# A change to a kernel

A Trainium2 kernel in raw Bass for eight cores. Each change is traced through the code before it is run; then its result is given, and at the end why.

## The inputs

From the reference program:

~~~python
kernel_name = 'mk_adaln_d1_jaxref_1024_7e81a6'
def setup_inputs(seed: int = 0):
    np.random.seed(seed)
    _w = jnp.asarray
    def _L0_attn_setup():
        import jax, jax.numpy as jnp
        import numpy as np
        K_HEADS = 16
        key = jax.random.key(seed)
        k1, k2 = jax.random.split(key)
        z = jax.random.normal(k1, (2, 2048, 1024), dtype=jnp.float32)
        W_qkv = jax.random.normal(k2, (3072, 1024), dtype=jnp.float32) * (1.0 / np.sqrt(1024))
        return {'z': z, 'W_qkv': W_qkv}
    _L0_attn_in = _L0_attn_setup()
    def _L0_ffn_setup():
        import jax, jax.numpy as jnp
        import numpy as np
        HIDDEN = 1024
        INNER = 4096
        def _weight_quant(w):
            scale = 1.0 / jnp.clip(jnp.mean(jnp.abs(w)), 1e-05)
            wq = jnp.clip(jnp.round(w * scale), -1.0, 1.0) / scale
            return w + jax.lax.stop_gradient(wq - w)
        def _act_quant(x):
            scale = 127.0 / jnp.clip(jnp.max(jnp.abs(x), axis=-1, keepdims=True), 1e-05)
            xq = jnp.clip(jnp.round(x * scale), -128.0, 127.0) / scale
            return x + jax.lax.stop_gradient(xq - x)
        def _bitlinear(x, w):
            return jnp.einsum('bsi,oi->bso', _act_quant(x), _weight_quant(w))
        key = jax.random.key(seed)
        k0, k1, k2, k3 = jax.random.split(key, 4)
        x = jax.random.normal(k0, (4, 2048, HIDDEN), dtype=jnp.float32)
        w_gate = jax.random.normal(k1, (INNER, HIDDEN), dtype=jnp.float32) / np.sqrt(HIDDEN)
        w_up = jax.random.normal(k2, (INNER, HIDDEN), dtype=jnp.float32) / np.sqrt(HIDDEN)
        w_down = jax.random.normal(k3, (HIDDEN, INNER), dtype=jnp.float32) / np.sqrt(INNER)
        return {'x': x, 'w_gate': w_gate, 'w_up': w_up, 'w_down': w_down}
    _L0_ffn_in = _L0_ffn_setup()
    _L0_c = _w((lambda *s: np.random.randn(*s).astype(np.float32) * 0.05)(8, 1024))
    _L0_wmod = _w((lambda *s: np.random.randn(*s).astype(np.float32) * 0.05)(1024, 6 * 1024) * (1024 ** -0.5))
    _d = {
        "L0_attn_z": _L0_attn_in["z"],
        "L0_attn_W_qkv": _L0_attn_in["W_qkv"],
        "L0_ffn_w_gate": _L0_ffn_in["w_gate"],
        "L0_ffn_w_up": _L0_ffn_in["w_up"],
        "L0_ffn_w_down": _L0_ffn_in["w_down"],
        "L0_c": _L0_c,
        "L0_wmod": _L0_wmod,
    }
    _x0 = _d["L0_attn_z"]
    _d["L0_attn_z"] = jax.random.normal(jax.random.fold_in(jax.random.key(seed), 1), (8, 2048, 1024), dtype=_x0.dtype)
    del _x0
    return _d
~~~

## The kernel

This version passes the check below. Parts that the changes do not touch are left out, as marked.

~~~python
import numpy as np
import concourse.bass as bass
import concourse.mybir as mybir
from collections import defaultdict, deque, namedtuple
from concourse.bass_utils import run_bass_kernel_spmd
F32 = mybir.dt.float32
BF16 = mybir.dt.bfloat16
I32 = mybir.dt.int32
FP8 = mybir.dt.float8e4
AF = mybir.ActivationFunctionType
ALU = mybir.AluOpType
AX = mybir.AxisListType.X
D, T, NH, DH, NI = 1024, 2048, 16, 64, 4096
NP = NH // 2
NDB = D // 128
RND = 1.5 * 2.0 ** 23
EPS = 1e-5
ROOT = float(127 << 22)
TOP = 320.0
BANK_GAP = 3
NPT = 6
LAST = 32 * 16
ON_POOL = (1, 2, 3)
ON_ACT = (range(8), range(8), range(8), (1, 3, 4, 5, 7))
Job = namedtuple("Job", "kind a b c n cost bank use")
class Plan:
    def __init__(self):
        self.slots = []
        self.jobs = []
        self.jid = {}
        self.proj = defaultdict(list)
        self.av = defaultdict(list)
        self.rest = defaultdict(list)
        self.ln = defaultdict(list)
        self.qn = defaultdict(list)
        self.loads = defaultdict(list)
        self.parts = defaultdict(list)
        self.use = {}
        self.sqi = {}
        self.uses = [0] * 4
        self.piece = {}
        self.stg_uses = [0] * 4
        self.p1i = {}
        self.make()
    def bank(self, b):
        self.uses[b] += 1
        return b, self.uses[b]
    def job(self, kind, a, b, c, n, cost, bank):
        j = len(self.jobs)
        self.jobs.append(Job(kind, a, b, c, n, cost, *self.bank(bank)))
        self.jid[(kind, a, b, c)] = j
        if kind == "qk":
            self.sqi[(a, b, c)] = len(self.sqi)
        return j
    def make(self):
        order = [("qk", 0, 1, 0), ("v", 0, 0, 0), ("v", 0, 1, 0),
                 ("qk", 0, 1, 1), ("nm", 0, 1, 0), ("v", 0, 2, 0), ("v", 0, 3, 0),
                 ("qk", 0, 1, 2), ("nm", 0, 1, 1), ("v", 0, 4, 0), ("v", 0, 5, 0),
                 ("qk", 0, 1, 3), ("nm", 0, 1, 2), ("v", 0, 6, 0), ("nm", 0, 1, 3),
                 ("qk", 0, 0, 0), ("v", 0, 7, 0), ("nm", 0, 0, 0)]
        size = {"qk": (8, 1.0), "nm": (1, 1.0), "v": (16, 0.5), "sc": (1, 0.5)}
        ends = [0.0] * 4
        for j, o in enumerate(order):
            self.job(*o, *size[o[0]], j % 4)
            ends[j % 4] = 1e-3 * j
            self.proj[("P", (0, 0, 0, 1, 1, 1, 1, 2, 2, 2, 2, 3, 3, 3, 3, 3, 3, 3)[j])].append(
                (j, 0, self.jobs[j].n))
        ended = len(order)
        queue, st = deque(), {"cur": None, "at": 0, "due": 0.0, "ended": ended, "one": False,
                              "now": 0}
        scaled, meaned = set(), set()
        def put(kind, a, b, c, first=False):
            n, cost = size[kind]
            (queue.appendleft if first else queue.append)((kind, a, b, c, n, cost))
            st["due"] += n * cost
        def run(slot, budget):
            used = 0.0
            while used < budget:
                if st["cur"] is None:
                    if not queue:
                        return
                    if budget < 1e6 and st["now"] - min(ends[:2]) < BANK_GAP:
                        return
                    b = 1 if st["one"] or ends[1] < ends[0] else 0
                    st["cur"], st["at"] = self.job(*queue.popleft(), b), 0
                j = st["cur"]
                J = self.jobs[j]
                i0 = st["at"]
                while st["at"] < J.n and used < budget:
                    st["at"] += 1
                    used += J.cost
                    st["due"] -= J.cost
                self.proj[slot].append((j, i0, st["at"]))
                if st["at"] == J.n:
                    ends[J.bank] = st["now"] if budget < 1e6 else st["now"] + 1e-3 * st["ended"]
                    st["ended"] += 1
                    st["cur"] = None
                    if J.kind == "sc":
                        scaled.add(J.a)
        bg = deque()
        for m in range(2):
            bg.extend(("mean", m, k) for k in range(32))
        bg.append(("sum", 0, 0))
        bg.extend(("mod", 0, k) for k in range(24, 48))
        bg.append(("sum", 1, 0))
        for m in range(2):
            bg.extend(("tern", m, k) for k in range(32))
        bg.extend(("mean", 2, k) for k in range(32))
        bg.append(("sum", 2, 0))
        bg.extend(("tern", 2, k) for k in range(32))
        later = deque()
        rest = deque()
        held = [False] * 4
        bgs = {"under": 0, "credit": 0, "ahead": 7, "n": 0}
        def part(slot, kind, m, k):
            if kind == "scale":
                put("sc", m, 0, 0, True)
                return True
            if kind == "p1":
                if m not in scaled:
                    return False
                self.p1i[(m, k)] = len(self.p1i)
            if kind == "p2" and (m, k) not in self.p1i:
                return False
            if kind in ("mean", "p2"):
                held[self.piece[("mean" if kind == "mean" else "tern", m, k)][0]] = False
            self.parts[slot].append((kind, m, k))
            return True
        def tick(slot, step, start):
            for _ in range(len(later)):
                when, what, last = later.popleft()
                if when <= step and part(slot, *what):
                    bgs["under"] -= last
                else:
                    later.append((when, what, last))
            if start:
                bgs["credit"] += 1
                bgs["ahead"] = start
            if bgs["credit"] and bg and bgs["under"] < 4 and not held[bgs["n"] % 4]:
                bgs["credit"] -= 1
                bgs["under"] += 1
                kind, m, k = bg.popleft()
                if kind in ("mean", "tern"):
                    b = bgs["n"] % 4
                    bgs["n"] += 1
                    held[b] = True
                    self.stg_uses[b] += 1
                    self.piece[(kind, m, k)] = (b, self.stg_uses[b])
                if kind != "sum":
                    self.loads[slot].append((kind, m, k))
                ps = {"mean": ["mean"], "tern": ["p1", "p2"], "mod": ["mod"],
                      "sum": ["sum", "scale"] if m != 1 else ["sum", "vb", "scale"]}[kind]
                for i, p in enumerate(ps):
                    later.append((step + bgs["ahead"] + 3 * i, (p, m, k), i == len(ps) - 1))
        def queue_group(c, q):
            todo = [(c, 0, q + 1)] if q < 3 else []
            if c + 1 == NP:
                todo = [(c, 0, n) for n in ((1, 2), (3,), (), ())[q]]
            else:
                todo += [(c + 1, 1, n) for n in ((0,), (1,), (2, 3), ())[q]]
                todo += [(c + 1, 0, 0)] if q == 3 else []
            more = [((c + 1) // 2, 2 * q + u) for u in range(2)] if c % 2 and c + 1 < NP else []
            norm = None
            for t in todo:
                put("qk", *t)
                if norm:
                    put("nm", *norm)
                norm = t
            for i, t in enumerate(more):
                put("v", *t, 0)
                if norm and i == 0:
                    put("nm", *norm)
                    norm = None
            if norm:
                put("nm", *norm)
        side, qside, ready, x2 = deque(), deque(), set(), set()
        def ln_stage(slot):
            g, name = side.popleft()
            if name in ("stat0", "maxT", "spread"):
                self.use[(name, g)] = self.bank(0)
            if name == "scale3":
                ready.add(g)
            if name:
                self.ln[slot].append((g, name))
        def qn_stage(slot):
            g, name = qside.popleft()
            if name in ("maxT", "spread"):
                self.use[("q" + name, g)] = self.bank(1)
            if name:
                self.qn[slot].append((g, name))
        def norm2(g, wide):
            w = []
            if wide:
                a = ([["load"]] + [w] * (9 if g == 0 else 5) +
                     [["cast0"], ["cast1"], w, ["stat0", "cast2"], ["stat1", "cast3"], w, ["stat2"],
                      ["stat3"], w, ["var"], ["root"], ["recip"]] +
                     [["times%d" % j, "minus%d" % j] for j in range(4)] +
                     [["affine0", "affine1"], ["affine2", "affine3"], ["size0", "size1"],
                      ["larger1", "size2"], ["larger2", "size3"], ["larger3"], w, w, w, ["maxT"],
                      w, w, w, ["spread"], ["scale0", "scale1"], ["scale2", "scale3"]])
            else:
                a = [["load"], w, w, ["cast0"], ["cast1"], ["stat0", "cast2"], ["stat1", "cast3"],
                     ["stat2"], ["stat3"], ["var"], ["root"], ["recip"], ["times0"], ["minus0"],
                     ["affine0", "times1"], ["minus1"], ["affine1", "size0", "times2"], ["minus2"],
                     ["affine2", "size1", "times3"], ["minus3", "larger1"], ["affine3", "size2"],
                     ["size3", "larger2"], ["larger3"], w, ["maxT"], w, ["spread"],
                     ["scale0"], ["scale1"], ["scale2"], ["scale3"]]
            side.extend((g, names) for names in a)
        def ln_stages(slot):
            g, names = side.popleft()
            for name in names:
                side.appendleft((g, name))
                ln_stage(slot)
        def quant(g):
            qside.extend((g, n) for n in
                         ["comb", "", "maxT", "", "spread"] + ["q%d" % i for i in range(16)])
        avs = deque(range(LAST))
        step, began = 0, False
        while avs:
            s, slot = step, ("s", step)
            self.slots.append(slot)
            kt = s % 16
            if s < LAST:
                st["now"] = s
                if kt == 0:
                    run(("g", s), 1e9)
                    queue_group(s // 64, s // 16 % 4)
            while avs and (avs[0] // 16) * 16 + 4.3 + 0.92 * (avs[0] % 16) <= s and avs[0] <= s - 2:
                a = avs.popleft()
                self.av[slot].append(a)
                if a % 16 == 15:
                    rest.append(("divide", a // 16, s + 1))
            if s < LAST:
                run(slot, st["due"] / max(1, (12 if kt in (2, 3, 4) else 15) - kt))
            if rest and rest[0][2] <= s:
                what, g, _ = rest.popleft()
                self.rest[slot].append((what, g))
                if what == "divide":
                    rest.append(("add", g, s + 1))
                else:
                    x2.add(g)
            if s >= 29 * 16 and 28 in x2 and not queue and st["cur"] is None:
                if not began:
                    began = True
                    st["one"] = True
                    norm2(0, True)
                if side:
                    ln_stages(slot)
            tick(slot, s, 9 if s % 16 in ((0, 2, 4, 7, 9, 11, 13) if s < 470 else ()) else None)
            step += 1
        while rest:
            what, g, _ = rest.popleft()
            self.rest[("end",)].append((what, g))
            if what == "divide":
                rest.append(("add", g, 0))
        while side:
            ln_stages(("end",))
        hooks = [0]
        def hook_a(slot, rate):
            for _ in range(rate):
                if side:
                    ln_stages(slot)
            if qside:
                qn_stage(slot)
            if bg or later:
                hooks[0] += 3
                bgs["credit"] += 1
                tick(slot, step + hooks[0], 4 if bg else None)
                run(slot, 1e9)
        norm2(1, True)
        for i in range(16):
            hook_a(("A", 0, i), 3)
        while side:
            ln_stages(("pre", 1))
        quant(0)
        norm2(2, False)
        for i in range(16):
            hook_a(("A", 1, i), 1)
        self.extra = 0
        while bg or later:
            hook_a(("A", 1, 16 + self.extra), 1)
            self.extra += 1
        for g in range(1, 8):
            while qside:
                qn_stage(("preC", g))
            quant(g)
            if g + 2 < 8:
                norm2(g + 2, False)
            for i in range(16):
                if side:
                    ln_stages(("C", g - 1, i))
                if qside:
                    qn_stage(("C", g - 1, i))
            if g < 7:
                while g + 1 not in ready:
                    ln_stages(("pre", g + 1))
                for i in range(16):
                    hook_a(("A", g + 1, i), 1)
        while qside:
            qn_stage(("preC", 8))
class View:
    def __init__(self, eng):
        self.eng = eng
        self.seen = {}
    def wait_ge(self, sem, count):
        if self.seen.get(sem.name, 0) < count:
            self.eng.wait_ge(sem, count)
            self.seen[sem.name] = count
def build_nc():
    nc = bass.Bass("TRN2", target_bir_lowering=False)
    plan = Plan()
    def din(name, shape, dt=F32):
        return nc.dram_tensor(name, shape, dt, kind="ExternalInput").ap()
    x_d = din("x", [T, D])
    xT_d = din("xT", [D, T])
    c_d = din("c", [1, D])
    wmod_d = din("wmodT", [6 * D, D])
    wqk_d = din("wqk", [NP * 128, 2048])
    wv_d = din("wv", [4 * 128, 2048])
    wg_d = din("wg", [128, 32768])
    wu_d = din("wu", [128, 32768])
    wd_d = din("wd", [128, 32768])
    identf_d = din("identf", [128, 128])
    onesf_d = din("onesf", [128, 128])
    onesb_d = din("onesb", [128, 128], BF16)
    bswap_d = din("bswap", [128, 128], BF16)
    cst_d = din("cst", [128, 4])
    x2_d = nc.dram_tensor("x2d", [4 * NP * 128, 512], F32, kind="Internal").ap()
    td_d = nc.dram_tensor("td", [128, 32768], FP8, kind="Internal").ap()
    out_d = nc.dram_tensor("outT", [D, T], F32, kind="ExternalOutput").ap()
    base = -(-nc.sbuf_base // 32) * 32
    KB = 1024
    def at(name, kb, shape, dt):
        return nc.alloc_sbuf_tensor_at(name, shape, dt, offset=base + int(kb * KB))[:]
    ident = at("ident", 0, [128, 128], F32)
    onesf = at("ones_f", 0.5, [128, 128], F32)
    onesb = at("ones_b", 1, [128, 128], BF16)
    bswap = at("b_swap", 1.25, [128, 128], BF16)
    cst = at("cst_s", 1.5, [128, 4], F32)
    modv = at("modv", 1.53125, [128, 48], F32)
    avec = at("avec", 1.71875, [128, 8], F32)
    bvec = at("bvec", 1.75, [128, 8], F32)
    gav = at("gav", 1.78125, [128, 8], F32)
    gbv = at("gbv", 1.8125, [128, 8], F32)
    gtmp = at("gtmp", 1.84375, [128, 16], F32)
    bns = at("bns", 1.90625, [128, 4 * 12], F32)
    bnm = at("bnm", 2.09375, [128, 8], F32)
    rstd = at("rstd", 2.6875, [128, 48], F32)
    macc = at("macc", 206, [128, 96], F32)
    mstat = at("mstat", 2.34375, [128, 12], F32)
    nkm = at("nkm", 2.40625, [128, 16], F32)
    m1 = at("m1", 2.5625, [128, 16], F32)
    sc1 = at("sc1", 2.625, [128, 8], F32)
    sc2 = at("sc2", 2.65625, [128, 8], F32)
    o = 3
    tg = at("tg", o, [128, 32768], FP8)
    tu = at("tu", o + 32, [128, 32768], FP8)
    xin = [at("xin%d" % i, (o, o, 145, 173)[i // 4] + 16 * (i // 4 == 1) + 4 * (i % 4),
              [128, 1024], F32) for i in range(16)]
    wm = [at("wm%d" % i, o + 32 + 4 * i if i < 6 else 67 + 4 * (i - 6) if i < 14 else
             (189, 199)[i - 14], [128, 1024], F32) for i in range(16)]
    cB = at("cB", o + 56, [128, 1024], F32)
    mjunk = at("mjunk", o + 60, [128, 1024], F32)
    o = 67
    hA = at("hA", o, [128, NDB * T], BF16)
    o = 99
    Vt = [at("Vt%d" % i, o + 8 * i, [128, 32 * 128], BF16) for i in range(3)]
    Kz = [[at("Kz%d%d" % (i, h), o + 24 + 8 * i + 4 * h, [128, T], BF16) for h in range(2)]
          for i in range(2)]
    Qz = [[at("Qz%d%d" % (i, h), o + 40 + 2 * i + h, [128, 512], BF16) for h in range(2)]
          for i in range(3)]
    o = 145
    PT = [at("PT%d" % i, o + 2 * i, [128, 1024], BF16) for i in range(NPT)]
    Av = at("Av", 157, [128, 1024], F32)
    o = 161
    wqk = [at("wqk%d" % i, o + 4 * i, [128, 2048], BF16) for i in range(2)]
    wv = at("wv", o + 8, [128, 2048], BF16)
    o = 173
    stg = [at("stg%d" % i, o + 4 * i, [128, 1024], F32) for i in range(4)]
    o = 189
    Rt = at("Rt", o, [128, 512], F32)
    Dt = at("Dt", o + 2, [128, 1024], F32)
    xr = [at("xr%d" % i, o + 6 + 2 * i, [128, 512], F32) for i in range(2)]
    sqn = [at("sqn%d" % i, o + 10 + i, [128, 512], BF16) for i in range(2)]
    yrt = at("yrt", o + 12, [128, 512], F32)
    tdo = [at("tdo%d" % i, o + 14 + i, [128, 1024], FP8) for i in range(2)]
    Dc = at("Dc", o + 16, [128, 32], F32)
    o = 67
    x2n = at("x2n", o, [128, 2048], F32)
    lb = [at("lb%d" % i, o + 8 + i, [128, 512], BF16) for i in range(2)]
    lq = [at("lq%d" % i, o + 10 + i, [128, 512], BF16) for i in range(2)]
    la = [at("la%d" % i, o + 8 + 2 * i, [128, 512], F32) for i in range(2)]
    hq = [at("hq%d" % i, o + 12 + 4 * i, [128, 2048], BF16) for i in range(2)]
    lmu = at("lmu", o + 20, [128, 256], F32)
    lvr = at("lvr", o + 21, [128, 256], F32)
    lrs = at("lrs", o + 22, [128, 256], F32)
    alB = [at("alB%d" % i, o + 23 + i, [128, 256], F32) for i in range(2)]
    dg1 = at("dg1", o + 25, [128, 512], F32)
    lam = at("lam", o + 27, [128, 256], F32)
    s2B = at("s2B", o + 28, [128, 256], F32)
    gmB = [at("gmB%d" % i, o + 29 + i, [128, 256], F32) for i in range(2)]
    gup = [at("gup%d" % i, 99 + 32 * i, [128, 32 * 256], F32) for i in range(2)]
    gq = [at("gq%d" % i, 99 + 32 * i, [128, 16 * 1024], BF16) for i in range(2)]
    o = 163
    sg = [at("sg%d" % i, (o, o + 2, o + 35)[i], [128, 512], F32) for i in range(3)]
    o = 189
    vq = [at("vq%d" % i, o + 2 * i, [128, 512], F32) for i in range(2)]
    mab = at("mab", o + 4, [128, 512], F32)
    mab1 = at("mab1", o + 6, [128, 256], F32)
    dg2 = at("dg2", o + 7, [128, 512], F32)
    ot = [at("ot%d" % i, o + 11 + 2 * i, [128, 512], F32) for i in range(2)]
    o = 167
    dt8 = [at("dt8%d" % i, o + 4 * i, [128, 4096], FP8) for i in range(4)]
    xo = [at("xo%d" % i, o + 16 + 2 * i, [128, 512], F32) for i in range(3)]
    psS = nc.alloc_psum_tensor("psS", [128, 2048], F32)[:]
    psV = nc.alloc_psum_tensor("psV", [128, 1024], F32)[:]
    psA, psD = psV[:, 0:512], psV[:, 512:1024]
    psP = nc.alloc_psum_tensor("psP", [128, 1024], F32)[:]
    def bankS(i):
        return psS[:, i * 512:(i + 1) * 512]
    def bankP(i):
        if i > 1:
            return (psA, psD)[i - 2]
        return psP[:, i * 512:(i + 1) * 512]
    def bc3(ap2, rep):
        return ap2.unsqueeze(1).broadcast_to([128, rep, ap2.shape[1]])
    def half(hd):
        return slice(64 * hd, 64 * hd + 64)
    lo, hi = slice(0, 64), slice(64, 128)
    x3 = x2n.rearrange("p (c t) -> p c t", c=8)
    where = (la[0], la[1], dg1, la[1])
    sem = nc.alloc_semaphore
    d_const, d_const2, d_c = sem("d_const"), sem("d_const2"), sem("d_c")
    d_x = [sem("d_x%d" % i) for i in range(16)]
    d_wm = [sem("d_wm%d" % i) for i in range(16)]
    d_wqk = [sem("d_wqk%d" % i) for i in range(2)]
    d_wv = sem("d_wv")
    d_stg = [sem("d_stg%d" % i) for i in range(4)]
    d_td = [sem("d_td%d" % i) for i in range(2)]
    d_xr = [sem("d_xr%d" % i) for i in range(2)]
    d_x2 = [sem("d_x2_%d" % i) for i in range(2)]
    d_x2n = sem("d_x2n")
    d_dt = [sem("d_dt%d" % i) for i in range(4)]
    d_xo = [sem("d_xo%d" % i) for i in range(3)]
    d_out = [sem("d_out%d" % i) for i in range(3)]
    pe_turn, pe_proj, pe_score, pe_av = sem("pe_turn"), sem("pe_proj"), sem("pe_score"), sem("pe_av")
    pe_stat, pe_lnT, pe_lnS = sem("pe_stat"), sem("pe_lnT"), sem("pe_lnS")
    pe_gate, pe_up, pe_down = sem("pe_gate"), sem("pe_up"), sem("pe_down")
    pe_qT, pe_qS = sem("pe_qT"), sem("pe_qS")
# ... lines 450 to 469 left out
    def k_ready(c, n):
        J = jobs[jid[("qk", c, 1, n)]]
        return out[J.bank], J.use
    def v_ready(c, u):
        J = jobs[jid[("v", c // 2, u, 0)]]
        return out[J.bank], J.use
    def wm_slot(k):
        return k if k < 16 else k % 6
    def wm_count(k):
        return 16 * sum(wm_slot(i) == wm_slot(k) for i in range(k + 1))
    def wm_before(k):
        return max([i + 1 for i in range(k) if wm_slot(i) == wm_slot(k)], default=0)
    steps = plan.slots
    def tensor_program():
        pe, te = View(nc.tensor), nc.tensor
        def turn(n):
# ... lines 486 to 489 left out
            for db in range(8):
                b = db % 4
                if 8 * n + db >= 4:
# ... lines 493 to 495 left out
                    else:
                        pe.wait_ge(turn_v, sum(i not in ON_ACT[3] for i in range(p % 8)) + 1)
                for i in range(4):
                    t = n * 4 + i
# ... lines 500 to 502 left out
        def take(b, use):
            if use > 1:
                pe.wait_ge(out[b], use - 1)
        def proj(j, i0, i1):
            J = jobs[j]
# ... lines 508 to 523 left out
            elif J.kind == "v":
# ... lines 525 to 528 left out
                for i in range(i0, i1):
                    k, db = i // 8, i % 8
                    kt = 2 * u + k
                    ins = te.matmul(bank[:, k * 256:(k + 1) * 256],
                                    hA[:, db * T + kt * 128:db * T + (kt + 1) * 128],
                                    wv[:, db * 256:(db + 1) * 256],
                                    start=(db == 0), stop=(db == 7))
# ... lines 536 to 542 left out
        def scores(s):
            g, kt = s // 16, s % 16
            c, q = g // 4, g % 4
            b = s % 2
            if s >= 2:
                pe.wait_ge(act_exp, s - 1)
            pe.wait_ge(*k_ready(c, kt // 4))
            pe.wait_ge(q_done, 4 * c + q + 1)
            for hd in range(2):
                ins = te.matmul(bankS(2 * b + hd), Kz[c % 2][hd][:, kt * 128:(kt + 1) * 128],
                                Qz[g % 3][hd], start=True, stop=True)
            ins.then_inc(pe_score, 1)
        def weigh(a):
            g, kt = a // 16, a % 16
            c = g // 4
            if kt == 0:
                if g:
                    pe.wait_ge(av_out, g)
                pe.wait_ge(out[2], plan.uses[2])
                pe.wait_ge(out[3], plan.uses[3])
            pe.wait_ge(act_exp, a + 1)
            pe.wait_ge(*v_ready(c, kt // 2))
            for hd in range(2):
                vo = (kt * 2 + hd) * 128
                ins = te.matmul((psA, psD)[hd], Vt[c % 3][:, vo:vo + 128],
                                PT[a % NPT][:, hd * 512:(hd + 1) * 512],
                                start=(kt == 0), stop=(kt == 15))
            ins.then_inc(pe_av, 1)
        def norm2(g, stage):
            if stage[:4] == "stat":
                j = int(stage[4])
                b = j % 2
                bank = bankP(0)
                if j == 0:
                    take(*plan.use[("stat0", g)])
                pe.wait_ge(act_cast, 4 * g + j + 1)
                for k in range(2):
                    te.matmul(bank[:, 0:256], onesb, lb[b][:, k * 256:(k + 1) * 256],
                              start=(j == 0 and k == 0), stop=False)
                for k in range(2):
                    ins = te.matmul(bank[:, 256:512], onesb, lq[b][:, k * 256:(k + 1) * 256],
                                    start=False, stop=(j == 3 and k == 1))
                ins.then_inc(pe_stat, 1)
            elif stage == "maxT":
                take(*plan.use[("maxT", g)])
                pe.wait_ge(lam_done, g + 1)
                for k in range(2):
                    ins = te.transpose(bankP(0)[:, k * 128:(k + 1) * 128],
                                       lam[:, k * 128:(k + 1) * 128], ident)
                ins.then_inc(pe_lnT, 1)
            elif stage == "spread":
                take(*plan.use[("spread", g)])
                pe.wait_ge(dg_done, g + 1)
                for k in range(4):
                    ins = te.matmul(bankP(0)[:, k * 128:(k + 1) * 128], onesf,
                                    dg1[:, k * 128:(k + 1) * 128], start=True, stop=True)
                ins.then_inc(pe_lnS, 1)
# ... lines 600 to 614 left out
        def between(slot):
            for g, stage in plan.ln[slot]:
                norm2(g, stage)
            for g, stage in plan.qn[slot]:
                quant(g, stage)
            for piece in plan.proj[slot]:
                proj(*piece)
# ... lines 622 to 695 left out
        for slot in steps:
# ... lines 697 to 722 left out
    def scalar_program():
        act, se = View(nc.scalar), nc.scalar
        def spread_out(x):
            var4 = bass.AP(bnm.tensor, 1, [[8, 128], [2, 4]])
            act.wait_ge(x_var, x + 1)
            se.activation(rstd[:, 12 * x:12 * x + 4], var4, AF.Sqrt,
                          bias=cst[:, 0:1]).then_inc(x_sd, 1)
        def turned(n):
            for db in ON_ACT[n]:
                act.wait_ge(pe_turn, 8 * n + db + 1)
                act.wait_ge(avec_done, 1)
                se.activation(hA[:, db * T + n * 512:db * T + (n + 1) * 512], bankS(db % 4),
                              AF.Identity, scale=avec[:, db:db + 1],
                              bias=modv[:, db:db + 1]).then_inc(act_turn, 1)
        def squares(j):
            J = jobs[j]
            if J.kind == "qk":
                sq = plan.sqi[(J.a, J.b, J.c)]
                act.wait_ge(pe_proj, j + 1)
                if sq >= 2:
                    before = [k for k, i in plan.sqi.items() if i == sq - 2][0]
                    act.wait_ge(pe_proj, jid[("nm",) + before] + 1)
                se.activation(sqn[sq % 2], bankP(J.bank), AF.Square).then_inc(act_sq, 1)
        def squared(slot):
            for j, i0, i1 in plan.proj[slot]:
                if i1 == jobs[j].n:
                    squares(j)
        def norm2(g, stage):
            wide = g < 2
            j = int(stage[-1]) if stage[-1].isdigit() else 0
            if stage[:4] == "cast":
                b = j % 2
                act.wait_ge(d_x2n, 16 * (g + 1))
                if j >= 2:
                    act.wait_ge(pe_stat, 4 * g + j - 1)
                elif g:
                    act.wait_ge(lam_done, g)
                se.activation(lb[b], x2n[:, j * 512:(j + 1) * 512], AF.Copy)
                se.activation(lq[b], x2n[:, j * 512:(j + 1) * 512], AF.Square).then_inc(act_cast, 1)
            elif stage == "root":
                act.wait_ge(out[0], plan.use[("stat0", g)][1])
                se.activation(lvr, lvr, AF.Sqrt, bias=cst[:, 0:1]).then_inc(act_root, 1)
            elif stage[:6] == "affine" and not wide:
                act.wait_ge(cent, 4 * g + j + 1)
                act.wait_ge(vb_done, 1)
                for c in (2 * j, 2 * j + 1):
                    sl = x2n[:, c * 256:(c + 1) * 256]
                    ins = se.activation(sl, sl, AF.Identity, scale=bvec[:, c:c + 1],
                                        bias=modv[:, 24 + c:25 + c])
                ins.then_inc(aff, 1)
            elif stage[:4] == "size" and not wide:
                act.wait_ge(aff, 4 * g + j + 1)
                if j == 2:
                    act.wait_ge(pe_lnS, g)
                if j == 3:
                    act.wait_ge(ln_max, 3 * g + 1)
                se.activation(where[j], x2n[:, j * 512:(j + 1) * 512], AF.Abs).then_inc(siz, 1)
        def quant(g, stage):
            if stage[0] == "q":
                i = int(stage[1:])
                act.wait_ge(v_vq, 16 * g + i + 1)
                se.activation(vq[i % 2], vq[i % 2], AF.Identity, bias=cst[:, 1:2]).then_inc(act_off, 1)
                act.wait_ge(act_off, 16 * g + i + 1)
                se.activation(gq[g % 2][:, i * 1024:i * 1024 + 512], vq[i % 2], AF.Identity,
                              bias=cst[:, 2:3]).then_inc(act_gq, 1)
# ... lines 788 to 801 left out
        def gate_up(g):
            def size_of(i):
                act.wait_ge(v_gup, 16 * g + i + 1)
                se.activation(sg[i % 3], gup[g % 2][:, i * 512:(i + 1) * 512],
                              AF.Abs).then_inc(act_abs, 1)
            for i in range(16):
                act.wait_ge(v_ty, 16 * g + i + 1)
                se.activation(sg[i % 3], sg[i % 3], AF.Silu).then_inc(act_silu, 1)
                if i:
                    size_of(i - 1)
                between(("A", g, i))
            size_of(15)
# ... lines 814 to 834 left out
        for slot in steps:
# ... lines 836 to 864 left out
    def vector_program():
        dve, ve = View(nc.vector), nc.vector
        own = [0]
        def then(ins):
            ins.then_inc(own_v, 1)
            own[0] += 1
        def wait_own():
            dve.wait_ge(own_v, own[0])
        def mod_dot(k):
            dve.wait_ge(d_wm[wm_slot(k)], wm_count(k))
            dve.wait_ge(silu_c, 1)
            dve.wait_ge(mod_done, k)
            ve.scalar_tensor_tensor(mjunk, wm[wm_slot(k)], 1.0, cB, ALU.mult, ALU.mult,
                                    accum_out=modv[:, k:k + 1]).then_inc(mod_done, 1)
        def gate_vec(dst, col, done):
            src = modv[:, col:col + 8]
            tq, uq = gtmp[:, 0:8], gtmp[:, 8:16]
            dve.wait_ge(mod_done, col + 8)
            ve.tensor_scalar(tq, src, 0.25, None, ALU.max)
            ve.tensor_scalar(uq, src, -0.25, None, ALU.min)
            then(ve.tensor_scalar(dst, src, 0.0, None, ALU.is_ge))
            wait_own()
            then(ve.tensor_sub(tq, tq, uq))
# ... lines 888 to 910 left out
        def take_out(j):
            J = jobs[j]
# ... lines 913 to 927 left out
            elif J.kind == "nm":
                c, w, n = J.a, J.b, J.c
                dve.wait_ge(pe_proj, j + 1)
                dve.wait_ge(q_done, sum(jobs[i].kind == "nm" and not jobs[i].b for i in range(j)))
                if w:
                    ve.reduce_max(nkm[:, n:n + 1], bank, axis=AX).then_inc(out[J.bank], 1)
                    if n == 3:
# ... lines 935 to 939 left out
                        wait_own()
                        ve.tensor_scalar(nkm[:, 6 + c % 2:7 + c % 2], nkm[:, 5:6], -1.0, None,
                                         ALU.mult).then_inc(km_done, 1)
                else:
# ... lines 944 to 958 left out
            else:
                ms = mstat[:, 4 * J.a:4 * J.a + 4]
                dve.wait_ge(pe_proj, j + 1)
                ve.tensor_scalar(ms[:, 0:1], bank[:, 0:1], 1.0 / (NI * D), 1e-5, ALU.mult,
                                 ALU.max).then_inc(out[J.bank], 1)
                dve.wait_ge(out[J.bank], J.use)
                ve.reciprocal(ms[:, 1:2], ms[:, 0:1]).then_inc(scale_done, 1)
        def taken_out(slot):
            for j, i0, i1 in plan.proj[slot]:
                if i1 == jobs[j].n:
                    take_out(j)
        def divide(g):
            dve.wait_ge(av_out, g + 1)
            then(ve.transpose(Dt[hi, :], Av[hi, :]))
            wait_own()
            then(ve.reciprocal(Dc[hi, :], Dt[hi, :].rearrange("p (j i) -> p j i", i=32)[:, :, 0]))
            wait_own()
            then(ve.transpose(Dt[lo, :].rearrange("p (j i) -> p j i", i=32),
                              Dc[hi, :].unsqueeze(2).broadcast_to([64, 32, 32])))
            wait_own()
            ve.tensor_tensor(Rt[lo, :], Av[lo, 0:512], Dt[lo, 0:512], ALU.mult)
            ve.tensor_tensor(Rt[hi, :], Av[lo, 512:1024], Dt[lo, 512:1024],
                             ALU.mult).then_inc(div_done, 1)
        def add_residual(g):
            b = g % 2
            c = g // 4
            dve.wait_ge(div_done, g + 1)
            dve.wait_ge(d_xr[b], 16 * (g // 2 + 1))
            dve.wait_ge(gav_done, 1)
            ve.scalar_tensor_tensor(xr[b], Rt, gav[:, c:c + 1], xr[b], ALU.mult,
                                    ALU.add).then_inc(x2_done, 1)
        def norm2(g, stage):
# ... lines 991 to 994 left out
            if stage == "var":
                dve.wait_ge(pe_stat, 4 * g + 4)
                then(ve.tensor_scalar(lmu, bank[:, 0:256], 1.0 / D, None, ALU.mult))
                wait_own()
                then(ve.tensor_mul(lrs, lmu, lmu))
# ... lines 1000 to 1022 left out
            elif stage[:4] == "size" and wide:
# ... lines 1024 to 1026 left out
                h = x2n[:, j * 512:(j + 1) * 512]
                ve.scalar_tensor_tensor(where[j], h, -1.0, h, ALU.mult, ALU.max).then_inc(siz, 1)
            elif stage[:6] == "larger":
                dve.wait_ge(siz, 4 * g + j + 1)
# ... lines 1031 to 1036 left out
            elif stage == "maxT":
# ... lines 1038 to 1041 left out
                dve.wait_ge(out[0], plan.use[("maxT", g)][1])
                then(ve.tensor_scalar(mm1, mm1, EPS, None, ALU.max))
                wait_own()
                then(ve.reciprocal(sc1[:, 0:2], mm1))
                wait_own()
                ve.tensor_scalar(sc1[:, 0:2], sc1[:, 0:2], 127.0, None, ALU.mult)
                dve.wait_ge(scale_done, 1)
                then(ve.tensor_scalar(sc1[:, 2:4], mm1, mstat[:, 0:1], 1.0 / 127.0,
# ... lines 1050 to 1052 left out
                for k in range(4):
                    ins = ve.tensor_scalar(dg1[:, k * 128:(k + 1) * 128], ident, sc1[:, k:k + 1],
                                           None, ALU.mult)
                ins.then_inc(dg_done, 1)
            elif stage == "spread":
# ... lines 1058 to 1077 left out
        def quant(g, stage):
# ... lines 1079 to 1083 left out
            elif stage == "maxT":
# ... lines 1085 to 1088 left out
                dve.wait_ge(out[1], plan.use[("qmaxT", g)][1])
                then(ve.tensor_scalar(m2, m2, EPS, None, ALU.max))
                wait_own()
                then(ve.reciprocal(s2, m2))
                wait_own()
                ve.tensor_scalar(s2, s2, 127.0, None, ALU.mult)
                then(ve.tensor_mul(gm, m2, m1[:, 2 * g:2 * g + 2]))
                wait_own()
                dve.wait_ge(scale_done, 3)
                then(ve.tensor_scalar(gm, gm, mstat[:, 4:5], mstat[:, 8:9], ALU.mult, ALU.mult))
                wait_own()
                then(ve.tensor_scalar(gm, gm, 1.0 / (127.0 * 127.0), None, ALU.mult))
                wait_own()
                dve.wait_ge(pe_qS, g)
                for k in range(4):
                    ins = ve.tensor_scalar(dg2[:, k * 128:(k + 1) * 128], ident,
                                           sc2[:, 2 + k:3 + k], None, ALU.mult)
                ins.then_inc(v_dg2, 1)
            elif stage == "spread":
# ... lines 1108 to 1119 left out
        def background(slot):
            for kind, m, k in plan.parts[slot]:
# ... lines 1122 to 1133 left out
                elif kind == "vb":
                    dve.wait_ge(mod_done, 40)
                    ve.tensor_scalar(bvec, modv[:, 32:40], 1.0, None, ALU.add).then_inc(vb_done, 1)
                elif kind == "p2" and slot[0] == "s" and slot[1] < LAST:
                    b, use = plan.piece[("tern", m, k)]
# ... lines 1139 to 1142 left out
                    dst = tdo[k % 2] if m == 2 else (tg, tu)[m][:, k * 1024:(k + 1) * 1024]
                    ve.tensor_scalar(dst, stg[b], -RND, None, ALU.add,
                                     saturate=False).then_inc(stg_free[b], 1)
        def between(slot):
            for g, stage in plan.ln[slot]:
                norm2(g, stage)
            for g, stage in plan.qn[slot]:
                quant(g, stage)
            if slot == ("A", 0, 0):
                gate_vec(gbv, 40, gbv_done)
            background(slot)
            taken_out(slot)
# ... lines 1155 to 1159 left out
            def product(i):
                dve.wait_ge(act_silu, 16 * g + i + 1)
                dve.wait_ge(pe_up, 16 * g + i + 1)
                if i == 0 and g >= 2:
                    dve.wait_ge(pe_down, 8 * (g - 2) + 8)
                ve.tensor_tensor(gb[:, i * 512:(i + 1) * 512], sg[i % 3], bankS(2 + i % 2),
                                 ALU.mult).then_inc(v_gup, 1)
            def maximum(i):
                dve.wait_ge(act_abs, 16 * g + i + 1)
                if i == 0:
                    ve.tensor_copy(mab, sg[i % 3]).then_inc(v_mab, 1)
                else:
                    dve.wait_ge(v_mab, 16 * g + i)
                    ve.tensor_max(mab, mab, sg[i % 3]).then_inc(v_mab, 1)
# ... lines 1174 to 1209 left out
        dve.wait_ge(mod_done, 16)
        ve.tensor_scalar(avec, modv[:, 8:16], 1.0, None, ALU.add).then_inc(avec_done, 1)
        stats(1)
        stats(2)
# ... lines 1214 to 1216 left out
        for db in range(8):
            if db not in ON_ACT[3]:
                dve.wait_ge(pe_turn, 24 + db + 1)
                dve.wait_ge(avec_done, 1)
# ... lines 1221 to 1230 left out
        for slot in steps:
# ... lines 1232 to 1234 left out
            taken_out(slot)
            for what, g in plan.rest[slot]:
                (divide if what == "divide" else add_residual)(g)
            for g, stage in plan.ln[slot]:
                norm2(g, stage)
            background(slot)
        for what, g in plan.rest[("end",)]:
            (divide if what == "divide" else add_residual)(g)
        for g, stage in plan.ln[("end",)]:
            norm2(g, stage)
# ... lines 1245 to 1257 left out
    def gpsimd_program():
        pool, ge = View(nc.gpsimd), nc.gpsimd
        rows = {"tern": 0, "own": 0, "q": 0}
        def load_wqk(c):
            if c >= 2:
                pool.wait_ge(pe_proj, jid[("qk", c - 2, 0, 3)] + 1)
            ge.dma_start(out=wqk[c % 2], in_=wqk_d[c * 128:(c + 1) * 128, :]).then_inc(d_wqk[c % 2], 16)
        def load_wv(p):
            if p:
                pool.wait_ge(pe_proj, jid[("v", p - 1, 7, 0)] + 1)
            ge.dma_start(out=wv, in_=wv_d[p * 128:(p + 1) * 128, :]).then_inc(d_wv, 16)
        def shift_rows(slot):
            for j, i0, i1 in plan.proj[slot]:
                J = jobs[j]
                if J.kind == "nm" and not J.b and i1 == J.n:
                    c, n = J.a, J.c
                    col = nkm[:, 6 + c % 2:7 + c % 2]
# ... lines 1275 to 1286 left out
        def norm2(g, stage):
            j = int(stage[-1]) if stage[-1].isdigit() else 0
            xp = x3[:, 2 * j:2 * j + 2, :]
            if g == 0 and stage[:5] == "times":
                pool.wait_ge(ln_r, 1)
                ge.tensor_tensor(xp, xp, bc3(lrs, 2), ALU.mult).then_inc(own_g, 1)
                rows["own"] += 1
            elif g == 0 and stage[:5] == "minus":
                pool.wait_ge(own_g, rows["own"])
                ge.tensor_tensor(xp, xp, bc3(lmu, 2), ALU.subtract).then_inc(cent, 1)
        def background(slot):
            for kind, m, k in plan.parts[slot]:
                if kind == "p1":
# ... lines 1300 to 1307 left out
                    ge.tensor_scalar(stg[b], stg[b], RND + 1.0, RND - 1.0, ALU.min,
                                     ALU.max).then_inc(p1_done, 1)
                    rows["tern"] += 1
        def between(slot):
            for g, stage in plan.ln[slot]:
                norm2(g, stage)
            background(slot)
            shift_rows(slot)
        def add_out(g):
            for dp in range(4):
                n = 4 * g + dp
                pool.wait_ge(v_ot, n + 1)
                pool.wait_ge(d_xo[n % 3], 16 * (n // 3 + 1))
                ge.tensor_tensor(xo[n % 3], xo[n % 3], ot[dp % 2], ALU.add).then_inc(xo_done, 1)
# ... lines 1322 to 1346 left out
        for slot in steps:
# ... lines 1348 to 1369 left out
    def sync_program():
        sp, sy = View(nc.sync), nc.sync
        def x_load(t):
            sy.dma_start(out=xin[t], in_=x_d[t * 128:(t + 1) * 128, :]).then_inc(d_x[t], 16)
        def mod_load(k):
            b = wm_slot(k)
            sp.wait_ge(mod_done, wm_before(k))
            sy.dma_start(out=wm[b], in_=wmod_d[k * 128:(k + 1) * 128, :]).then_inc(d_wm[b], 16)
        def load_xr(g):
            b = g % 2
            c, q = g // 4, g % 4
            sp.wait_ge(d_x2[b], 16 * (g // 2))
            sy.dma_start(out=xr[b], in_=xT_d[c * 128:(c + 1) * 128,
                                             q * 512:(q + 1) * 512]).then_inc(d_xr[b], 16)
        def store_x2(g):
            b = g % 2
            c, q = g // 4, g % 4
            sp.wait_ge(x2_done, g + 1)
            sy.dma_start(out=x2_d[(q * NP + c) * 128:(q * NP + c + 1) * 128, :],
                         in_=xr[b]).then_inc(d_x2[b], 16)
            if g + 2 < 32:
                load_xr(g + 2)
        def norm2(g, stage):
            if stage == "load":
                q, off = g // 2, (g % 2) * 256
                last = 28 + q
                sp.wait_ge(d_x2[last % 2], 16 * (last // 2 + 1))
                if g:
                    sp.wait_ge(hq_done, g)
                sp.wait_ge(pe_proj, jid[("qk", 7, 0, 3)] + 1)
                src = bass.AP(x2_d.tensor, q * NP * 128 * 512 + off,
                              [[512, 128], [128 * 512, NP], [1, 256]])
                sy.dma_start(out=x3, in_=src).then_inc(d_x2n, 16)
# ... lines 1403 to 1419 left out
        def between(slot):
            for g, stage in plan.ln[slot]:
                norm2(g, stage)
            background(slot)
# ... lines 1424 to 1443 left out
        def store(n):
            g, dp = n // 4, n % 4
            sp.wait_ge(xo_done, n + 1)
            dst = bass.AP(out_d.tensor, 2 * dp * 128 * T + g * 256, [[T, 128], [128 * T, 2], [1, 256]])
            sy.dma_start(out=dst, in_=xo[n % 3].rearrange("p (k t) -> p k t",
                                                         k=2)).then_inc(d_out[n % 3], 16)
        def down(g):
            for dp in range(4):
                n = 4 * g + dp
                if n + 1 < 32:
                    down_loads(n + 1)
                if n:
                    store(n - 1)
                for i in range(4 if g < 7 else 0):
                    between(("C", g, 4 * dp + i))
# ... lines 1459 to 1476 left out
        for slot in steps:
            for what, g in plan.rest[slot]:
                if what == "add":
                    store_x2(g)
            between(slot)
        for what, g in plan.rest[("end",)]:
            if what == "add":
                store_x2(g)
        between(("end",))
# ... lines 1486 to 1510 left out
def kernel(L0_attn_z, L0_attn_W_qkv, L0_ffn_w_gate, L0_ffn_w_up, L0_ffn_w_down,
# ... lines 1512 to 1515 left out
    B = z.shape[0]
    ac = np.ascontiguousarray
    W = np.asarray(L0_attn_W_qkv, f32).reshape(NP, 2, 3, DH, NDB, 128)
    W = W.transpose(2, 0, 5, 4, 1, 3).reshape(3, NP, 128, NDB, 128)
    wqk = ac(np.stack([W[0], W[1]], axis=2).reshape(NP * 128, 2048))
    wv = ac(W[2].reshape(4, 2, 128, NDB, 128).transpose(0, 2, 3, 1, 4).reshape(4 * 128, 2048))
    def ffn_in(w):
        return ac(np.asarray(w, f32).reshape(32, 128, NDB, 128).transpose(3, 0, 2, 1)
                  .reshape(128, 32768))
# ... lines 1525 to 1529 left out
    shared = {
# ... lines 1531 to 1534 left out
        "cst": np.tile(np.array([[EPS, RND, -RND, 0.0]], f32), (128, 1)),
    }
    if "nc" not in _cache:
        _cache["nc"] = build_nc()
    nc = _cache["nc"]
# ... lines 1540 to 1550 left out
~~~

## The check

Each version is built for the chip and then run in the instruction-level simulator with its race detector on. The run must end, and the outputs must be finite and agree with the reference within bounds. A version can fail by a data race, a semaphore race, a deadlock, NaN or inf, wrong values, a read of memory that it has not written, or a refusal by the build. The simulator fills memory that was never written with NaN and refuses most reads of bytes that still belong to an earlier tile.

## Change 1, to the kernel above

~~~diff
--- before.py
+++ after.py
@@ -17,7 +17,7 @@
 EPS = 1e-5
 ROOT = float(127 << 22)
 TOP = 320.0
-BANK_GAP = 3
+BANK_GAP = 4
 NPT = 6
 LAST = 32 * 16
 ON_POOL = (1, 2, 3)
@@ -109,7 +109,7 @@
         bg.append(("sum", 2, 0))
         bg.extend(("tern", 2, k) for k in range(32))
         later = deque()
-        rest = deque()
+        rest, rest_end = deque(), [-9]
         held = [False] * 4
         bgs = {"under": 0, "credit": 0, "ahead": 7, "n": 0}
         def part(slot, kind, m, k):
@@ -127,9 +127,10 @@
             self.parts[slot].append((kind, m, k))
             return True
         def tick(slot, step, start):
+            quiet = not rest and step > rest_end[0] + 1
             for _ in range(len(later)):
                 when, what, last = later.popleft()
-                if when <= step and part(slot, *what):
+                if when <= step and quiet and part(slot, *what):
                     bgs["under"] -= last
                 else:
                     later.append((when, what, last))
@@ -231,7 +232,7 @@
                 if a % 16 == 15:
                     rest.append(("divide", a // 16, s + 1))
             if s < LAST:
-                run(slot, st["due"] / max(1, (12 if kt in (2, 3, 4) else 15) - kt))
+                run(slot, st["due"] / max(1, 11 - kt))
             if rest and rest[0][2] <= s:
                 what, g, _ = rest.popleft()
                 self.rest[slot].append((what, g))
@@ -239,6 +240,7 @@
                     rest.append(("add", g, s + 1))
                 else:
                     x2.add(g)
+                rest_end[0] = s
             if s >= 29 * 16 and 28 in x2 and not queue and st["cur"] is None:
                 if not began:
                     began = True
~~~

### Trace

1. The hunks in order.
- `BANK_GAP` 3 to 4 alters when `run` opens a job on projection banks 0 and 1.
- `rest_end` is a new planner cell.
- `tick` releases nothing from `later` unless `quiet`. This moves mean, sum, scale, mod, p1 and p2 parts, and so `stg` reuse and `scale_done`.
- The `run` divisor becomes `11 - kt`.
- `rest_end[0] = s` is set at each divide or add.

2. `BANK_GAP` and the divisor: does faster draining break a count? `take` and `out` use `J.use`, assigned with the job itself, and the `1e9` flush at `kt == 0` stays. Nothing printed breaks.

3. Which steps are not quiet? Value a = 16g+15 leaves `avs` at the first s ≥ 16g+18.1, so 16g+19. Divide runs at +20, add at +21, and `step > rest_end[0] + 1` first holds at +23. From period 1 on, kt 3 to 6 release nothing.

4. Does p1 sharing a tick with p2 hurt? `later` keeps its order, so p1 enters `p1i` first. Pool does p1 and another engine waits for it. This closes.

5. How far does the background slip? A start needs a credit, `under < 4` and `not held[n % 4]`. Means last 9 steps. Period 0 starts 7 and period 1 starts 6 (kt 0, 2, 7, 8, 9, 11). Period 2 starts 7 (0, 1, 2, 7, 9, 10, 11) and period 3 starts 6; the pair then repeats. Cumulative: 7, 13, 20, 26, 33, 39, 46, 52, 59, 65. Item 65, `sum 0`, starts in period 9. The 24 mods keep that rhythm: 72, 78, 85. In period 13, `sum 1` starts at kt 9 and the first tern at kt 11.

6. Terns last 12 steps. Period 14 starts #2 to #7 at kt 0, 1, 7, 8, 12, 13. Period 15 starts #8 to #11 at kt 7, 8, 9, 10. Their p2 dues are 19 to 22, which is kt 3 to 6 of the next period, all blocked until kt 7. So the rate locks at four per 16 steps. Periods 16 to 28 reach #63, and #64 starts at s = 471.

7. Means of matrix 2: m1, m2, m3 start at 472 to 474. m4 needs the buffer of tern #64, held until 487. Then m4 to m7 start at 487 to 490, m8 to m10 at 496 to 498, m11 at 503, m12 to m14 at 505 to 507, m15 at 512, m16 at 514. At 515 the last weigh leaves `avs`, the step is not quiet, and the loop ends. Credits are ample: 206 earned, 170 spent. Sixteen means remain.

8. The hooks advance 3 each, from step 516, with lead 4 and one start per hook. m17 to m32 take hooks 0 to 15, all of `("A", 0, i)`. `("sum", 2, 0)` starts at hook 16, step 567. Its sum part is due at 571, released at hook 18 (573); scale is due at 574, released at hook 19 (576). `run(slot, 1e9)` then places the `sc` job of matrix 2 in slot `("A", 1, 3)`.

9. Who needs that scale? `quant(0)` queues "comb", "", "maxT", so "maxT" falls in `("A", 1, 2)`. Its vector code has `dve.wait_ge(scale_done, 3)`. The only printed increment is `ve.reciprocal(ms[:, 1:2], ms[:, 0:1]).then_inc(scale_done, 1)` in `take_out`, once per `sc` job, also on VectorE. The third lies in slot `("A", 1, 3)`, after the wait. `between` runs `plan.qn` before `taken_out`, so slot order puts the wait first.

10. Can VectorE pass the wait? The Trainium skill on PSUM states that its queue is strict FIFO, and each engine has its own instruction stream; a wait ahead of the only increment on the same stream never ends. Vector, then the engines that need `v_dg2`, stop.

11. Was this safe before the diff? Without blocked steps, terns ran at about four per 12 steps, so the 64 terns ended near step 400 and `sum 2` fell before the loop's end. The constant 3 was then met early.

12. The background, gate_up and part of quant are left out; they cannot supply a third increment from the printed counts. Mean parts now in "A" slots may raise other questions, but the wait of step 9 is met on every schedule. The forecast is a hang on `scale_done`.

Verdict before the run: it deadlocks (chance of passing: 8 in 100).

### Result

The version deadlocked.

~~~text
DeadlockException: Deadlock detected!
simulate(): machine quiescent with 5 timeline(s) still parked — deadlock:
  Core 0: DVE waits for an instruction of its own.
  Core 0: DVE is stuck at I-16224 (EventSemaphore, just before kernel.py:1100): scale_done (Sem201) is 2 and must be >= 3. DVE I-16246 (Reciprocal, kernel.py:967) would add 1, but comes 22 instructions after this wait, on the same engine.
  Core 0: SP is stuck at I-19327 (EventSemaphore, just before kernel.py:1410): stg_free0 (Sem224) is 40 and must be >= 41. ACT I-13150 (Activation, kernel.py:802) would add 1, but comes 15 instructions after I-13135, where ACT is stuck; 7 more instructions would add to it.
  Core 0: PE is stuck at I-5052 (EventSemaphore, just before kernel.py:541): sum_done (Sem200) is 2 and must be >= 3. DVE I-16234 (TensorReduce, kernel.py:1132) would add 1, but comes 10 instructions after I-16224, where DVE is stuck.
  Core 0: ACT is stuck at I-13135 (EventSemaphore, just before kernel.py:811): v_ty (Sem207) is 19 and must be >= 20. DVE I-16237 (TensorTensor, kernel.py:1180) would add 1, but comes 13 instructions after I-16224, where DVE is stuck; 108 more instructions would add to it.
  Core 0: PL is stuck at I-18551 (EventSemaphore, just before kernel.py:1306): scale_done (Sem201) is 2 and must be >= 3. DVE I-16246 (Reciprocal, kernel.py:967) would add 1, but comes 22 instructions after I-16224, where DVE is stuck.
~~~

## Trying a fix

Steps 6 to 9 found it: `scale_done` is 2 at the wait for 3, and the Reciprocal follows 22 instructions later on DVE. `quiet` pins tern pieces, due after 12 steps, at four per period. A lead of 8 instead of 9 frees them sooner and keeps `quiet`.

~~~diff
--- before.py
+++ after.py
@@ -249,5 +249,5 @@
                 if side:
                     ln_stages(slot)
-            tick(slot, s, 9 if s % 16 in ((0, 2, 4, 7, 9, 11, 13) if s < 470 else ()) else None)
+            tick(slot, s, 8 if s % 16 in ((0, 2, 4, 7, 9, 11, 13) if s < 470 else ()) else None)
             step += 1
         while rest:
~~~

Terns settle at five starts per period, at kt 2, 7, 8, 9 and 13. The 64th starts in period 25 and `sum 2` at step 473; its scale part, due at 484, is released at 487, well before quant(0). The hooks again carry only terns. The risk is a left-out wait or buffer reuse that the moved parts, the wider bank gap or the faster projections upset. Chance of passing: 77 in 100.

The patched version passed the check.

The run confirms that the third increment of `scale_done` now precedes the wait; the step counts behind it were not printed, and the patched version was not run on a chip. The forecast placed `sum 2` too early: the tern pieces still in flight, and the steps that are not quiet, hold back the first means of matrix 2, so by the printed planner `sum 2` starts at step 480 and its scale part is due and released at 491. That is still inside the main loop. The patch cures the fault by moving the work and adds no wait. It keeps all of the change and gives up one step of lead between each load and its part in the main loop. Queueing `quant(0)` later was another place.

## Why change 1 failed

The deciding rule is that an increment placed after a wait on the same engine's stream cannot meet it. It is in the code's slot order and in the message. A chip would hang too: the PSUM page of the Trainium skill gives VectorE a strict FIFO queue. Before the change only pace protected these lines: by count, about four terns per 12 steps put `sum 2` inside the main loop, and nothing in the planner tied it to `quant(0)`.

The trace in hindsight. The forecast was right, by the real cause. Step 9 decided it and holds, resting on the placement of steps 5 to 8. Step 10 is wrong about what the other engines stop at: the message shows none at `v_dg2`. PE stands at `sum_done`, ACT at `v_ty`, Pool at `scale_done` itself and SP at `stg_free0`, behind ACT. That touches only the consequences.

The recount agrees with the trace: 65 items by period 9, tern #64 at 471, sixteen means left, sum released at 573, scale at 576. For the patched version it gives tern #64 at step 408, in period 25. The means of matrix 2 start at 409, 413 and 418, then four in every eight steps from 423, the 32nd at 479; the pass is consistent with that.

Step 4's engine for p2 and step 2's "Nothing printed breaks" lean partly on left-out lines. Step 11's timing of the earlier version is an estimate.

To carry over. When a planner change delays background work, count where the last item lands against every constant wait for it, and check that its increment precedes the wait in the same engine's stream.
